# Column-sliced weight loading and splitting, and a later placement of the feed-forward memory stages in the last two attention trips and the tail

A Trainium2 kernel in raw Bass, reviewed for correctness before it was run.

## The reference

~~~python
import numpy as np
import jax
import jax.numpy as jnp
def _softmax(x, axis=-1):
    return jax.nn.softmax(x, axis=axis)
def _gelu(x):
    return jax.nn.gelu(x, approximate=True)
def _silu(x):
    return jax.nn.silu(x)
def _sigmoid(x):
    return jax.nn.sigmoid(x)
def _layernorm(x, axis=-1, eps=1e-05):
    m = jnp.mean(x, axis=axis, keepdims=True)
    v = jnp.var(x, axis=axis, keepdims=True)
    return (x - m) / jnp.sqrt(v + eps)
def _scatter_add(tgt, idx, src, axis=0):
    return tgt.at[idx].add(src)
def _segment_sum(src, seg, n):
    return jax.ops.segment_sum(src, seg, n)
kernel_name = 'mk_decoder_postln_d1_seqx_r8_3db201'
def setup_inputs(seed: int=0):
    np.random.seed(seed)
    _w = jnp.asarray
    def _rec_inputs():
        import jax
        import jax.numpy as jnp
        _rk = jax.random.key(seed)
        x = -0.0003929 + 0.9999 * jax.random.normal(jax.random.fold_in(_rk, 1), (16, 64, 512), jnp.float32)
        _lenS = 64 - jax.random.randint(jax.random.fold_in(_rk, 7), (16,), 0, max(1, 64 // 4) + 1, jnp.int32)
        _lenS2 = 64 - jax.random.randint(jax.random.fold_in(_rk, 8), (16,), 0, max(1, 64 // 4) + 1, jnp.int32)
        _ctx_1024P = jax.random.normal(jax.random.fold_in(_rk, 11), (16, 16, 128), jnp.float32)
        _ctx_1024c = jax.random.dirichlet(jax.random.fold_in(_rk, 511), 0.3 * jnp.ones((16,), jnp.float32), (16, 64))
        _ctx_1024t = jnp.einsum('bsk,bkd->bsd', _ctx_1024c, _ctx_1024P)
        _ctx_1024t = _ctx_1024t * jax.lax.rsqrt(jnp.mean(jnp.square(_ctx_1024t)) + 1e-12) * 0.953939
        ctx_1024 = -1.39393e-06 + 0.999914 * (_ctx_1024t + 0.3 * jax.random.normal(jax.random.fold_in(_rk, 611), (16, 64, 128), jnp.float32))
        return (x, ctx_1024)
    x, ctx_1024 = _rec_inputs()
    def _L0_attn_setup():
        import jax, jax.numpy as jnp
        import numpy as np
        import math
        B, L, D, H = (32, 64, 512, 32)
        HD = D // H
        key = jax.random.key(seed)
        ks = jax.random.split(key, 9)
        s = 1.0 / math.sqrt(D)
        return {'x': jax.random.normal(ks[0], (B, L, D), jnp.float32), 'Wq': jax.random.normal(ks[1], (D, D), jnp.float32) * s, 'bq': jax.random.normal(ks[2], (D,), jnp.float32) * s, 'Wk': jax.random.normal(ks[3], (D, D), jnp.float32) * s, 'bk': jax.random.normal(ks[4], (D,), jnp.float32) * s, 'Wv': jax.random.normal(ks[5], (D, D), jnp.float32) * s, 'bv': jax.random.normal(ks[6], (D,), jnp.float32) * s, 'Wo': jax.random.normal(ks[7], (D, D), jnp.float32) * s, 'bo': jax.random.normal(ks[8], (D,), jnp.float32) * s}
    _L0_attn_all = _L0_attn_setup()
    _L0_attn_in = {k: v for k, v in _L0_attn_all.items() if k in ('Wq', 'bq', 'Wk', 'bk', 'Wv', 'bv', 'Wo', 'bo')}
    del _L0_attn_all
    def _L0_xattn_setup():
        import jax, jax.numpy as jnp
        import numpy as np
        import math
        DIM_V = 64
        key = jax.random.key(seed)
        k1, k2, k3, k4, k5, k6 = jax.random.split(key, 6)
        B, C, N, M = (8, DIM_V, 512, 128)
        pcd_up = jax.random.normal(k1, (B, C, N), dtype=jnp.float32)
        pcd_down = jax.random.normal(k2, (B, C, M), dtype=jnp.float32)
        s = 1.0 / math.sqrt(C)
        Wq = jax.random.normal(k3, (C, C), dtype=jnp.float32) * s
        Wk = jax.random.normal(k4, (C, C), dtype=jnp.float32) * s
        Wv = jax.random.normal(k5, (C, C), dtype=jnp.float32) * s
        Wskip = jax.random.normal(k6, (C, C), dtype=jnp.float32) * s
        return {'pcd_up': pcd_up, 'pcd_down': pcd_down, 'Wq': Wq, 'Wk': Wk, 'Wv': Wv, 'Wskip': Wskip}
    _L0_xattn_all = _L0_xattn_setup()
    _L0_xattn_in = {k: v for k, v in _L0_xattn_all.items() if k in ('Wq', 'Wk', 'Wv', 'Wskip')}
    del _L0_xattn_all
    def _L0_ffn_setup():
        import jax, jax.numpy as jnp
        import numpy as np
        HID, BOT, RDIM, NSLOT, K, VB = (512, 64, 48, 128, 8, 32)
        TAU_LOW, TAU_HIGH, EARLY_EXIT = (0.5, 2.0, 0.05)
        def _uncertainty(h, Wu1, bu1, Wu2, bu2):
            var = jnp.var(h, axis=-1)
            log_var = jnp.log1p(var)
            norm_var = log_var / (jnp.mean(log_var) + 1e-06)
            learned = (jax.nn.gelu(h @ Wu1.T + bu1) @ Wu2.T + bu2)[..., 0]
            return jnp.clip(norm_var * 0.5 + jax.nn.sigmoid(learned) * 2.5, 0.0, 5.0)
        key = jax.random.key(seed)
        ks = jax.random.split(key, 12)
        B, S = (2, 256)
        return {'hidden_states': jax.random.normal(ks[0], (B, S, HID), dtype=jnp.float32), 'Wq': jax.random.normal(ks[1], (BOT, HID), dtype=jnp.float32) / np.sqrt(HID), 'Wr': jax.random.normal(ks[2], (RDIM, BOT), dtype=jnp.float32) / np.sqrt(BOT), 'aux_keys': jax.random.normal(ks[3], (NSLOT, BOT), dtype=jnp.float32) * 0.01, 'aux_values': jax.random.normal(ks[4], (NSLOT, HID), dtype=jnp.float32) * 0.02, 'Wvd': jax.random.normal(ks[5], (VB, HID), dtype=jnp.float32) * 0.1 / np.sqrt(HID), 'Wvu': jax.random.normal(ks[6], (HID, VB), dtype=jnp.float32) * 0.1 / np.sqrt(VB), 'Wu1': jax.random.normal(ks[7], (HID // 4, HID), dtype=jnp.float32) / np.sqrt(HID), 'bu1': jnp.zeros((HID // 4,), dtype=jnp.float32), 'Wu2': jax.random.normal(ks[8], (1, HID // 4), dtype=jnp.float32) * 0.01, 'bu2': jnp.zeros((1,), dtype=jnp.float32), 'gate_w1': jnp.float32(0.5), 'gate_bias': jnp.float32(-1.0), 'log_rel': jnp.zeros((NSLOT,), dtype=jnp.float32)}
    _L0_ffn_all = _L0_ffn_setup()
    _L0_ffn_in = {k: v for k, v in _L0_ffn_all.items() if k in ('Wq', 'Wr', 'aux_keys', 'aux_values', 'Wvd', 'Wvu', 'Wu1', 'bu1', 'Wu2', 'bu2', 'gate_w1', 'gate_bias', 'log_rel')}
    del _L0_ffn_all
    return {'x': x, 'ctx_1024': ctx_1024, 'L0_attn_Wq': _L0_attn_in['Wq'], 'L0_attn_bq': _L0_attn_in['bq'], 'L0_attn_Wk': _L0_attn_in['Wk'], 'L0_attn_bk': _L0_attn_in['bk'], 'L0_attn_Wv': _L0_attn_in['Wv'], 'L0_attn_bv': _L0_attn_in['bv'], 'L0_attn_Wo': _L0_attn_in['Wo'], 'L0_attn_bo': _L0_attn_in['bo'], 'L0_xattn_Wq': _L0_xattn_in['Wq'], 'L0_xattn_Wk': _L0_xattn_in['Wk'], 'L0_xattn_Wv': _L0_xattn_in['Wv'], 'L0_xattn_Wskip': _L0_xattn_in['Wskip'], 'L0_ffn_Wq': _L0_ffn_in['Wq'], 'L0_ffn_Wr': _L0_ffn_in['Wr'], 'L0_ffn_aux_keys': _L0_ffn_in['aux_keys'], 'L0_ffn_aux_values': _L0_ffn_in['aux_values'], 'L0_ffn_Wvd': _L0_ffn_in['Wvd'], 'L0_ffn_Wvu': _L0_ffn_in['Wvu'], 'L0_ffn_Wu1': _L0_ffn_in['Wu1'], 'L0_ffn_bu1': _L0_ffn_in['bu1'], 'L0_ffn_Wu2': _L0_ffn_in['Wu2'], 'L0_ffn_bu2': _L0_ffn_in['bu2'], 'L0_ffn_gate_w1': _L0_ffn_in['gate_w1'], 'L0_ffn_gate_bias': _L0_ffn_in['gate_bias'], 'L0_ffn_log_rel': _L0_ffn_in['log_rel']}
def reference(x, ctx_1024, L0_attn_Wq, L0_attn_bq, L0_attn_Wk, L0_attn_bk, L0_attn_Wv, L0_attn_bv, L0_attn_Wo, L0_attn_bo, L0_xattn_Wq, L0_xattn_Wk, L0_xattn_Wv, L0_xattn_Wskip, L0_ffn_Wq, L0_ffn_Wr, L0_ffn_aux_keys, L0_ffn_aux_values, L0_ffn_Wvd, L0_ffn_Wvu, L0_ffn_Wu1, L0_ffn_bu1, L0_ffn_Wu2, L0_ffn_bu2, L0_ffn_gate_w1, L0_ffn_gate_bias, L0_ffn_log_rel):
    import jax
    import jax.numpy as jnp
    def _L0_attn_ref(x, Wq, bq, Wk, bk, Wv, bv, Wo, bo):
        import jax, jax.numpy as jnp
        import numpy as np
        import math
        B, L, D, H = (32, 64, 512, 32)
        HD = D // H
        b, l, d = x.shape
        h, hd = (H, HD)
        q = (x @ Wq.T + bq).reshape(b, l, h, hd).transpose(0, 2, 1, 3)
        k = (x @ Wk.T + bk).reshape(b, l, h, hd).transpose(0, 2, 1, 3)
        v = (x @ Wv.T + bv).reshape(b, l, h, hd).transpose(0, 2, 1, 3)
        scores = jnp.einsum('bhqd,bhkd->bhqk', q, k) / math.sqrt(hd)
        causal = jnp.tril(jnp.ones((l, l), bool))
        scores = jnp.where(causal, scores, -jnp.inf)
        att = jax.nn.softmax(scores, axis=-1)
        out = jnp.einsum('bhqk,bhkd->bhqd', att, v)
        out = out.transpose(0, 2, 1, 3).reshape(b, l, d)
        return out @ Wo.T + bo
    def _L0_xattn_ref(pcd_up, pcd_down, Wq, Wk, Wv, Wskip):
        import jax, jax.numpy as jnp
        import numpy as np
        import math
        DIM_V = 64
        q = jnp.einsum('oc,bcn->bon', Wq, pcd_up)
        k = jnp.einsum('oc,bcm->bom', Wk, pcd_down)
        v = jnp.einsum('oc,bcm->bom', Wv, pcd_down)
        C = q.shape[1]
        scale = jnp.sqrt(jnp.asarray(C, dtype=q.dtype))
        energy = jnp.einsum('bcn,bcm->bnm', q, k) / scale
        attention = jax.nn.softmax(energy, axis=-1)
        x = jnp.einsum('bnm,bcm->bcn', attention, v)
        skip = jnp.einsum('oc,bcn->bon', Wskip, pcd_up)
        return skip + x
    def _L0_ffn_ref(hidden_states, Wq, Wr, aux_keys, aux_values, Wvd, Wvu, Wu1, bu1, Wu2, bu2, gate_w1, gate_bias, log_rel):
        import jax, jax.numpy as jnp
        import numpy as np
        HID, BOT, RDIM, NSLOT, K, VB = (512, 64, 48, 128, 8, 32)
        TAU_LOW, TAU_HIGH, EARLY_EXIT = (0.5, 2.0, 0.05)
        def _uncertainty(h, Wu1, bu1, Wu2, bu2):
            var = jnp.var(h, axis=-1)
            log_var = jnp.log1p(var)
            norm_var = log_var / (jnp.mean(log_var) + 1e-06)
            learned = (jax.nn.gelu(h @ Wu1.T + bu1) @ Wu2.T + bu2)[..., 0]
            return jnp.clip(norm_var * 0.5 + jax.nn.sigmoid(learned) * 2.5, 0.0, 5.0)
        query = hidden_states @ Wq.T
        rq = query @ Wr.T
        rk = aux_keys @ Wr.T
        router_scores = jnp.einsum('bsr,nr->bsn', rq, rk) / np.sqrt(RDIM) + log_rel
        top_scores, top_idx = jax.lax.top_k(router_scores, K)
        sel_keys = aux_keys[top_idx]
        attn = jnp.einsum('bsd,bskd->bsk', query, sel_keys) / np.sqrt(BOT) + log_rel[top_idx]
        w = jax.nn.softmax(attn, axis=-1)
        sel_vals = aux_values[top_idx]
        aux_out = jnp.einsum('bsk,bskh->bsh', w, sel_vals)
        aux_out = aux_out @ Wvd.T @ Wvu.T
        u = _uncertainty(hidden_states, Wu1, bu1, Wu2, bu2)
        u_norm = jnp.clip((u - TAU_LOW) / (TAU_HIGH - TAU_LOW), 0.0, 1.0)
        gate = jax.nn.sigmoid(gate_w1 * u_norm + gate_bias)
        gate = jnp.where(gate < EARLY_EXIT, 0.0, gate)
        return hidden_states + gate[..., None] * aux_out
    x = _layernorm(x + _L0_attn_ref(x, L0_attn_Wq, L0_attn_bq, L0_attn_Wk, L0_attn_bk, L0_attn_Wv, L0_attn_bv, L0_attn_Wo, L0_attn_bo), axis=-1)
    x = _layernorm(x + _L0_xattn_ref(x, ctx_1024, L0_xattn_Wq, L0_xattn_Wk, L0_xattn_Wv, L0_xattn_Wskip), axis=-1)
    x = _layernorm(x + _L0_ffn_ref(x, L0_ffn_Wq, L0_ffn_Wr, L0_ffn_aux_keys, L0_ffn_aux_values, L0_ffn_Wvd, L0_ffn_Wvu, L0_ffn_Wu1, L0_ffn_bu1, L0_ffn_Wu2, L0_ffn_bu2, L0_ffn_gate_w1, L0_ffn_gate_bias, L0_ffn_log_rel), axis=-1)
    return x
_drawn_inputs = setup_inputs
def setup_inputs(seed=0):
    import zlib
    import numpy as np
    out = dict(_drawn_inputs(seed))
    spreads = {'L0_ffn_bu1': (0.0, 2.0), 'L0_ffn_log_rel': (0.0, 2.0)}
    factors = {'L0_attn_bq': 5.279,
     'L0_attn_bk': 64.0,
     'L0_ffn_Wq': 54.25,
     'L0_ffn_Wr': 64.0,
     'L0_ffn_aux_keys': 53.96,
     'L0_ffn_aux_values': 52.602,
     'L0_ffn_Wvd': 53.147,
     'L0_ffn_Wvu': 52.101,
     'L0_ffn_Wu1': 64.0,
     'L0_ffn_Wu2': 64.0}
    for name, (base, spread) in spreads.items():
        noise = np.random.default_rng([zlib.crc32(name.encode()), seed]).standard_normal(out[name].shape)
        drawn = base * np.exp(spread * noise) if base else spread * noise
        out[name] = jnp.asarray(drawn.astype(out[name].dtype))
    for name, factor in factors.items():
        out[name] = (out[name] * factor).astype(out[name].dtype)
    return out
~~~

## The kernel before

This version passed the check below.

Parts that the change does not touch are left out, as marked.

~~~python
from contextlib import ExitStack
import numpy as np
import concourse.bass as bass
from concourse import mybir
F32 = mybir.dt.float32
F32R = mybir.dt.float32r
BF16 = mybir.dt.bfloat16
ALU = mybir.AluOpType
ACT = mybir.ActivationFunctionType
AX = mybir.AxisListType
P = 128
B, L, D = 16, 64, 512
H, HD = 32, 16
M = 128
BOT, RDIM, NSLOT, TOPK, VB, UH = 64, 48, 128, 8, 32, 128
NTOK = B * L
NT = NTOK // P
PB = P // L
KC = D // P
HG = D // P
HPG = P // HD
NP2 = H // 2
GT = 2
GW = GT * P
NG = NT // GT
VW = 2 * HD + 2
NF = 2 * NSLOT + UH
EPS = 1e-5
N_ROW = NF + UH + 3
SMALL = {"xq": (0, L, L), "xk": (L, L, L), "wr": (2 * L, RDIM, BOT), "wrt": (2 * L + BOT, BOT, RDIM),
         "akt": (2 * L + BOT + RDIM, BOT, NSLOT), "wvd": (2 * L + BOT + RDIM + NSLOT, P, KC * VB),
         "end": (2 * L + BOT + RDIM + NSLOT + KC * VB,)}
FAR = -1e30
TAKEN = -3e38
GELU_C = float(np.sqrt(2 / np.pi))
GELU_A = 0.044715
TAU_LOW, TAU_HIGH, EARLY_EXIT = 0.5, 2.0, 0.05
BUSY, QUIET = range(1, NT - 2), range(NT - 2, NT)
LAST_TWO = range(NT - 2, NT)
SHARED = (1, 2, 3)
TAIL = (slice(0, NT - 1), slice(NT - 1, NT))
SPLIT = ((0, 0), (0, 1), (1, 0))
def projection_fills(i):
    g = i // 2 + 1
    if i < 0 or g >= NG:
        return [None] * HG
    return [("K" if i % 2 == 0 else "Q", g, hg) for hg in range(HG)]
def tensor_units():
    units = [("K", 0, hg) for hg in range(HG)]
    units += [("Q", 0, hg) for hg in range(HG)] + [("G",), ("rk1",), ("V", 0), ("kk", 0), ("rk2",)]
    q = projection_fills(0)
    units += [("S", 0, 0), ("S", 0, 1), ("V", 1), ("T", 0, 0), ("kk", 1), ("T", 0, 1), ("a1",), ("PV", 0, 0), ("S", 0, 2),
              ("PV", 0, 1), ("S", 0, 3), ("vt", 0), ("U",), q[0], ("T", 0, 2), ("vt", 1), ("T", 0, 3), ("C", 0), q[1],
              ("C", 1), ("PV", 0, 2), ("PV", 0, 3), ("bo",), ("OT", 0), ("S", 1, 0), ("S", 1, 1), ("WO", 0), q[2]]
    for t in BUSY:
        u, w = t - 1, t - 2
        late, q = projection_fills(u)[3], projection_fills(t)
        units += [("F", w)] if w >= 0 else []
        units += [late, ("E", u, 0), ("T", t, 0), ("E", u, 1), ("T", t, 1), ("V", t + 1), ("PV", t, 0), ("S", t, 2),
                  ("PV", t, 1), ("S", t, 3), ("X", u, 0), q[0], ("T", t, 2), ("X", u, 1), ("T", t, 3), q[1], ("R", u),
                  ("PV", t, 2), ("PV", t, 3)]
        units += [("WT", w)] if w >= 0 else []
        units += [q[2], ("OT", t), ("S", t + 1, 0), ("HT", u), ("S", t + 1, 1), ("WO", t)]
    for t in QUIET:
        u, w = t - 1, t - 2
        units += [("F", w), projection_fills(u)[3]] if t == QUIET[0] else [("V", t), ("F", w)]
        units += [("S", t, 2), ("T", t, 0), ("E", u, 0), ("S", t, 3), ("T", t, 1), ("E", u, 1), ("PV", t, 0), ("PV", t, 1),
                  ("T", t, 2), ("X", u, 0), ("T", t, 3), ("PV", t, 2), ("X", u, 1), ("PV", t, 3), ("R", u)]
        if t + 1 < NT:
            units += [("S", t + 1, 0), ("OT", t), ("WO", t), ("S", t + 1, 1), ("HT", u), ("WT", w)]
        else:
            units += [("OT", t), ("AUX", 0), ("WO", t), ("HT", u), ("WT", w)]
    u = NT - 1
    units += [("AUX", 1), ("E", u, 0), ("E", u, 1), ("F", u - 1), ("X", u, 0), ("X", u, 1), ("R", u), ("WT", u - 1),
              ("AUX", 2), ("HT", u), ("mean",), ("AUX", 3), ("F", u), ("AUX", 4), ("AUX", 5), ("WT", u), ("AUX", 6),
              ("AUX", 7)]
    return units
BANKS = {"scores": (0, 1), "turned": (2, 3), "products": (4, 5), "opening": range(6),
         "memory": (6, 7, 1, 0)}
OPENING = [("K", 0, hg) for hg in range(HG)] + [("Q", 0, hg) for hg in range(HG)] + [("G",), ("rk1",), ("V", 0), ("kk", 0)]
CLASS_OF = {"S": "scores", "E": "scores", "R": "scores", "T": "turned", "X": "turned", "OT": "turned", "HT": "turned",
            "WT": "turned", "AUX": "memory", "rk2": "turned", "a1": "turned"}
def place_units(units):
    place, turn, uses = {}, {c: 0 for c in BANKS}, {}
    for key in units:
        if key[0] == "PV":
            continue
# ... lines 88 to 97 left out
def decoder_block(nc, a, out):
    units = tensor_units()
    place = place_units(units)
    with ExitStack() as ctx:
        def sb(name, shape, dt=F32):
            return ctx.enter_context(nc.sbuf_tensor(name, shape, dt))
        def sem(name):
            return ctx.enter_context(nc.semaphore(name))
        ps = [ctx.enter_context(nc.psum_tensor(f"bank{n}", [P, 512], F32)) for n in range(6)]
        o_ps = [ctx.enter_context(nc.psum_tensor(f"attn_out{n}", [P, 512], F32)) for n in range(2)]
# ... lines 108 to 178 left out
        wu1_raw, av_raw = pe2[:, 0], pe2[:, 1]
        wvu_raw = on[0:VB, :]
        fq = xs[0:BOT, 1, :]
        wt_cols = wt[:].rearrange("p t n -> p (t n)")
        small = wt_cols[:, 0:SMALL["end"][0]]
        xq_raw, xk_raw, wr_raw, wrt_raw, akt_raw, wvd_raw = (small[0:SMALL[n][1], SMALL[n][0]:SMALL[n][0] + SMALL[n][2]]
                                                             for n in ("xq", "xk", "wr", "wrt", "akt", "wvd"))
        wvd_raw = wvd_raw.rearrange("p (c n) -> p c n", c=KC)
        rk1 = wt_cols[0:RDIM, SMALL["end"][0]:SMALL["end"][0] + NSLOT]
        a1t, rkk = th[0:VB, :], fs[0:BOT, 0:2 * NSLOT]
        filled = [sem(f"filled{n}") for n in range(8)]
        drained = [sem(f"drained{n}") for n in range(8)]
        ld_w = {n: [sem(f"ld_{n}_{k}") for k in range(2)] for n in ("wk", "wq", "wv", "wo")}
        ld_x = sem("ld_x")
        ld_xs = [sem(f"ld_xs{n}") for n in range(2)]
        ld_bias = sem("ld_bias")
        ld_bo = sem("ld_bo")
        ld_small = sem("ld_small")
        ld_xa = sem("ld_xa")
        ld_ff = sem("ld_ff")
        ld_rows = sem("ld_rows")
        c_bd = sem("c_bd")
        c_ident = sem("c_ident")
        c_causal = sem("c_causal")
        c_norm = sem("c_norm")
# ... lines 204 to 237 left out
        N_XA, N_FF = PB + 1, 4
# ... lines 239 to 245 left out
            return drained[place[key][0]]
        def load_k_blocks(eng, t):
            g = t // GT
            for hg in range(HG):
                wait_drained(eng, ("K", g, hg))
            if t:
                wait_filled(eng, ("S", t - 1, HG - 1))
            else:
                eng.wait_ge(k_bd_zeroed, 1)
            for j in range(HPG):
                rows = slice(j * HD, (j + 1) * HD)
                eng.dma_start(k_bd[rows, :, j, :], kt[rows, g % 2, t % GT]).then_inc(k_bd_loaded, 16)
        block = ctx.enter_context(nc.Block())
        @block.sync
        def _(sp):
            def load_weight(name, raw):
                for k in range(2):
                    half = slice(k * KC // 2, (k + 1) * KC // 2)
                    sp.dma_start(raw[:, half, :], a[name + "_t"].rearrange("(c p) o -> p c o", p=P)[:, half, :]
                                 ).then_inc(ld_w[name][k], 16)
            def load_xt(g):
                if g:
                    sp.wait_ge(x_lo, g)
                if g == 2:
                    sp.wait_ge(w_lo["wo"], 2)
                    wait_filled(sp, ("bo",))
                sp.dma_start(x_raw[g], a["x_t"].rearrange("(c p) n -> p c n", p=P)[:, :, g * GW:(g + 1) * GW]
                             ).then_inc(ld_x, 16)
            def load_xs(t):
                if t == 1:
                    wait_filled(sp, ("C", 1))
                if t >= 2:
                    wait_filled(sp, ("R", t - 2))
                sp.dma_start(xs[:, t % 2, :], a["x"][t * P:(t + 1) * P, :]).then_inc(ld_xs[t % 2], 16)
            load_xt(0)
            load_weight("wk", w_raw[0])
            load_weight("wq", w_raw[1])
            sp.dma_start(bias_qkv[:].rearrange("p n c -> p (n c)"), a["bias_qkv"]).then_inc(ld_bias, 16)
            sp.dma_start(small, a["small"]).then_inc(ld_small, 16)
            sp.wait_ge(c_bd, 1)
            for b in range(PB):
                blk = slice(b * L, (b + 1) * L)
                sp.dma_start(bd_vs[blk, :, blk], a["xa_vs"].rearrange("r (k n) -> r k n", k=2)).then_inc(ld_xa, 16)
            sp.dma_start(fq, a["ff_wq"]).then_inc(ld_ff, 16)
            sp.dma_start(wvu_raw, a["ff_wvu_t"]).then_inc(ld_ff, 16)
            sp.wait_ge(w_lo["wk"], 2)
            load_weight("wv", w_raw[0])
            sp.wait_ge(w_lo["wq"], 2)
            load_xt(1)
            load_weight("wo", w_raw[1])
            sp.dma_start(ctx_raw, a["ctx"].rearrange("(t p) m -> p t m", p=P)).then_inc(ld_xa, 16)
            load_k_blocks(sp, 0)
            for k, name in enumerate(("ff_wu1_t", "ff_av_t")):
                sp.dma_start(pe2[:, k], a[name].rearrange("(c p) n -> p c n", p=P)).then_inc(ld_ff, 16)
            load_xs(0)
            sp.dma_start(bo_all[:], a["bo"].to_broadcast([P, D])).then_inc(ld_bo, 16)
            sp.dma_start(ff_rows[:], a["ff_rows"].to_broadcast([P, N_ROW])).then_inc(ld_rows, 16)
            for i in range(NT):
                if i + 1 < NT:
# ... lines 305 to 309 left out
            for t in range(NT):
                if t in LAST_TWO:
                    sp.wait_ge(last_ready, t - LAST_TWO[0] + 1)
                else:
                    sp.wait_ge(y_ready, t + 1)
                sp.dma_start(out[t * P:(t + 1) * P, :], h_all[:, t, :]).then_inc(stored, 16)
            sp.wait_ge(stored, 16 * NT)
        @block.gpsimd
        def _(pool):
            chain = [0]
            def link(ins):
                chain[0] += 1
                ins.then_inc(pool_chain, 1)
                pool.wait_ge(pool_chain, chain[0])
            nc.gpsimd.memset(bd_g[:], 0.0)
            nc.gpsimd.memset(bd_vs[:], 0.0).then_inc(c_bd, 1)
            link(nc.gpsimd.memset(ident[:], 0.0))
            link(nc.gpsimd.affine_select(out=ident[:], in_=ident[:], compare_op=ALU.not_equal, fill=1.0,
                                         base=0, pattern=[[-1, P]], channel_multiplier=1))
            nc.gpsimd.tensor_copy(ident_b[:], ident[:]).then_inc(c_ident, 1)
            nc.gpsimd.memset(norm_c[:, 0:1], EPS)
            nc.gpsimd.memset(norm_c[:, 1:2], EPS / 4)
            nc.gpsimd.memset(norm_c[:, 3:4], -1.0)
            nc.gpsimd.memset(norm_c[:, 2:3], -0.5).then_inc(c_norm, 1)
            def split_x(g):
                pool.wait_ge(x_hi, g + 1)
                nc.gpsimd.tensor_tensor(xt[g % 2][1][:], x_raw[g], xt[g % 2][0][:].bitcast(F32),
                                        ALU.subtract).then_inc(x_lo, 1)
            nc.gpsimd.memset(k_bd[:], 0.0).then_inc(k_bd_zeroed, 1)
            nc.gpsimd.memset(kk_bd[:], 0.0).then_inc(c_kk, 1)
            link(nc.gpsimd.memset(causal[:], 0.0))
            for b in range(PB):
                rows = causal[b * L:(b + 1) * L]
                nc.gpsimd.affine_select(out=rows, in_=rows, compare_op=ALU.is_ge, fill=FAR, base=0,
                                        pattern=[[0, HPG], [-1, L]], channel_multiplier=1).then_inc(c_causal, 1)
                pool.wait_ge(c_causal, b + 1)
            nc.gpsimd.memset(ones[:], 1.0).then_inc(c_ones, 1)
            pool.wait_ge(c_norm, 1)
            def split_weight(name, halves, raw):
                for c in range(KC):
                    pool.wait_ge(w_hi[name], c // 2 + 1)
                    last = nc.gpsimd.tensor_tensor(halves[1][:, c, :], raw[:, c, :], halves[0][:, c, :].bitcast(F32),
                                                   ALU.subtract)
                    if c % 2:
                        last.then_inc(w_lo[name], 1)
            def add_bias(t):
                pool.wait_ge(ld_xs[t % 2], 16 * (t // 2 + 1))
                if t == 0:
                    wait_drained(pool, ("bo",))
                nc.gpsimd.tensor_tensor(xs[:, t % 2, :], xs[:, t % 2, :], bo_all[:], ALU.add).then_inc(xb_ready, 1)
            def inv_std(n, t):
                eps = norm_c[:, 1:2] if n == 2 else norm_c[:, 0:1]
                pool.wait_ge(stat[n], t + 1)
                if n == 2 and t not in LAST_TWO:
                    nc.gpsimd.tensor_tensor(neg[:, t:t + 1], norm_c[:, 3:4], mv[:, n, t, 0:1], ALU.mult)
                link(nc.gpsimd.tensor_tensor(ve[:, n, t:t + 1], mv[:, n, t, 1:2], eps, ALU.add))
                nc.gpsimd.tensor_tensor(rs[:, n, t:t + 1], ve[:, n, t:t + 1], norm_c[:, 2:3],
                                        ALU.pow).then_inc(rstd[n], 1)
            split_x(1)
            pool.wait_ge(wu1_hi, 1)
            nc.gpsimd.tensor_tensor(cw[1][:, :, 2 * NSLOT:NF], wu1_raw, cw[0][:, :, 2 * NSLOT:NF].bitcast(F32),
                                    ALU.subtract).then_inc(wu1_lo, 1)
            split_weight("wo", wo, w_raw[1])
            for i in range(NT + 1):
# ... lines 374 to 381 left out
            for j in SHARED:
                wait_drained(pool, ("AUX", j))
                nc.gpsimd.tensor_tensor(h_all[:, j], gated[j - SHARED[0]], h_all[:, j], ALU.add).then_inc(shared_ready, 1)
            for t in range(NT):
                inv_std(2, t)
                if t not in LAST_TWO:
                    pool.wait_ge(rstd[2], t + 1)
                    nc.gpsimd.tensor_tensor(nb[:, t:t + 1], neg[:, t:t + 1], rs[:, 2, t:t + 1], ALU.mult
                                            ).then_inc(last_bias, 1)
        @block.scalar
        def _(act):
            def split_weight(name, halves, raw):
                for c in range(KC):
                    act.wait_ge(ld_w[name][c // 2], 16)
                    last = nc.scalar.copy(halves[0][:, c, :], raw[:, c, :])
                    if c % 2:
                        last.then_inc(w_hi[name], 1)
            def split_x(g):
                act.wait_ge(ld_x, 16 * (g + 1))
                if g >= 2:
                    wait_filled(act, ("V", GT * (g - 1) - 1))
                nc.scalar.copy(xt[g % 2][0][:], x_raw[g]).then_inc(x_hi, 1)
            def k_to_sbuf(g, hg):
                key = ("K", g, hg)
                wait_filled(act, key)
                if (g, hg) == (0, 0):
                    act.wait_ge(ld_bias, 16)
                if g >= 2 and hg == 0:
                    act.wait_ge(k_bd_loaded, 16 * HPG * GT * (g - 1))
                nc.scalar.activation(kt[:, g % 2, :, hg * PB:(hg + 1) * PB, :].rearrange("p t b k -> p t (b k)"),
                                     bank(key)[:, 0:GW].rearrange("p (t n) -> p t n", t=GT), ACT.Identity,
                                     bias=bias_qkv[:, 1, hg:hg + 1]).then_inc(is_drained(key), 1)
            def v_to_blocks(t):
# ... lines 415 to 418 left out
                if t >= 2:
                    act.wait_ge(pv_done, HG * (t - 1))
                for b in range(PB):
                    for h in range(2):
# ... lines 423 to 430 left out
            def probs_to_sbuf(t, hg):
                key, u = ("T", t, hg), HG * t + hg
                wait_filled(act, key)
                if u == 0:
                    act.wait_ge(x_lo, 2)
                if u >= 2:
                    act.wait_ge(pv_done, u - 1)
                nc.scalar.copy(pt[:, u % 2], bank(key)[:].rearrange("p (i q) -> p i q", i=4)
                               ).then_inc(is_drained(key), 1)
            def o_upper(t):
                key = ("OT", t)
                wait_filled(act, key)
                if t:
                    wait_filled(act, ("WO", t - 1))
                nc.scalar.copy(ot[0][:], bank(key)[:].rearrange("p (c q) -> p c q", c=KC)).then_inc(oh_ready, 1)
            def h_upper(u):
                key = ("HT", u)
                wait_filled(act, key)
                if u:
                    wait_filled(act, ("F", u - 1))
                nc.scalar.copy(ht[0][:], bank(key)[:].rearrange("p (c q) -> p c q", c=KC)).then_inc(hh_ready, 1)
            def exp_energy(u, j):
                key = ("E", u, j)
# ... lines 454 to 469 left out
            def gelu_square(w):
                wait_drained(act, ("F", w))
                nc.scalar.activation(sq[:], fs[:, 2 * NSLOT:NF], ACT.Square).then_inc(sq_ready, 1)
            def top8_exp(w):
                act.wait_ge(th_in, w + 1)
                nc.scalar.activation(th[:], sq[:], ACT.Tanh, scale=GELU_C).then_inc(th_ready, 1)
                act.wait_ge(am_ready, w + 1)
                if w:
                    wait_filled(act, ("WT", w - 1))
                nc.scalar.activation(wts[:], am[:], ACT.Exp, bias=amx[:, 1:2], accum_out=wsum[:, w:w + 1]
                                     ).then_inc(w_ready, 1)
            def weights_to_sbuf(w):
                key = ("WT", w)
                wait_filled(act, key)
                nc.scalar.copy(wt[:, w, :], bank(key)[:, 0:P]).then_inc(is_drained(key), 1)
            def log_variance(n):
                act.wait_ge(lv_in, n + 1)
# ... lines 487 to 497 left out
            act.wait_ge(ld_ff, 16 * N_FF)
            nc.scalar.copy(cw[0][:, :, 2 * NSLOT:NF], wu1_raw).then_inc(wu1_hi, 1)
            def c_upper(n):
                wait_filled(act, ("C", n))
# ... lines 502 to 528 left out
            for t in BUSY:
# ... lines 530 to 554 left out
                o_upper(t)
                h_upper(u)
                exp_scores(t + 1, 0)
                if t % 2 == 1 and (t + 1) // 2 + 1 < NG:
                    split_x((t + 1) // 2 + 1)
            for t in QUIET:
                u, w = t - 1, t - 2
                exp_scores(t, 1)
                if t == QUIET[0]:
                    fill(t - 1, 3)
                else:
                    v_to_blocks(t)
                probs_to_sbuf(t, 0)
                exp_scores(t, 2)
                exp_energy(u, 0)
                probs_to_sbuf(t, 1)
                exp_scores(t, 3)
                exp_energy(u, 1)
                probs_to_sbuf(t, 2)
                energy_to_sbuf(u, 0)
                probs_to_sbuf(t, 3)
                gelu_square(w)
                energy_to_sbuf(u, 1)
                o_upper(t)
                if t + 1 < NT:
                    exp_scores(t + 1, 0)
                top8_exp(w)
                h_upper(u)
                weights_to_sbuf(w)
            for n in range(2):
                exp_energy(NT - 1, n)
            for n in range(2):
                energy_to_sbuf(NT - 1, n)
            gelu_square(NT - 2)
            top8_exp(NT - 2)
            log_variance(0)
            weights_to_sbuf(NT - 2)
            log_variance(1)
            h_upper(NT - 1)
            def gate_tanh1(n):
                act.wait_ge(lrn_ready, TAIL[n].stop)
# ... lines 596 to 601 left out
            def gated_memory(n):
# ... lines 603 to 605 left out
                if n == 2:
                    act.wait_ge(pv_done, HG * NT)
                nc.scalar.activation(gated[n], bank(key)[:], ACT.Copy, scale=gs[:, SHARED[n]:SHARED[n] + 1]
                                     ).then_inc(is_drained(key), 1)
# ... lines 610 to 621 left out
            weights_to_sbuf(NT - 1)
            gate_tanh2(1)
            for j in range(LAST_TWO[0]):
                last_normalize(j)
        @block.vector
        def _(dve):
            chain = [0]
            def link(ins):
                chain[0] += 1
                ins.then_inc(dve_chain, 1)
                dve.wait_ge(dve_chain, chain[0])
            def split_weight(name, halves, raw):
                for c in range(KC):
                    dve.wait_ge(w_hi[name], c // 2 + 1)
                    last = nc.vector.tensor_tensor(halves[1][:, c, :], raw[:, c, :], halves[0][:, c, :].bitcast(F32),
                                                   ALU.subtract)
                    if c % 2:
                        last.then_inc(w_lo[name], 1)
            def q_to_sbuf(g, hg):
                key = ("Q", g, hg)
                wait_filled(dve, key)
                nc.vector.tensor_scalar(qt[:, hg, :], bank(key)[:, 0:GW], bias_qkv[:, 0, hg:hg + 1], None,
                                        ALU.add).then_inc(is_drained(key), 1)
            def shift_scores(t, hg):
                key, u = ("S", t, hg), HG * t + hg
                scores = bank(key)[:].rearrange("p (h k) -> p h k", h=HPG)
                wait_filled(dve, key)
                nc.vector.tensor_reduce(smax[:, u % 2], scores, AX.X, ALU.max).then_inc(smax_ready, 1)
                if u >= 2:
                    wait_filled(dve, ("T", (u - 2) // HG, (u - 2) % HG))
                dve.wait_ge(smax_ready, u + 1)
                nc.vector.tensor_tensor(pr[:, u % 2], scores, smax[:, u % 2].unsqueeze(2).to_broadcast([P, HPG, L]),
                                        ALU.subtract).then_inc(is_drained(key), 1)
            def norm_outputs(t, half):
                dve.wait_ge(pv_done, HG * t + 2 * half + 2)
                if t:
                    wait_filled(dve, ("OT", t - 1))
                link(nc.vector.reciprocal(o_rden[:, half], o_view[half][:, :, 2 * HD:VW]))
                nc.vector.tensor_tensor(on[:, half * D // 2:(half + 1) * D // 2].rearrange("p (n h d) -> p n h d", h=2, d=HD),
# ... lines 661 to 663 left out
            def o_lower(t):
                key = ("OT", t)
                dve.wait_ge(oh_ready, t + 1)
                nc.vector.tensor_tensor(ot[1][:], bank(key)[:].rearrange("p (c q) -> p c q", c=KC),
                                        ot[0][:].bitcast(F32), ALU.subtract).then_inc(is_drained(key), 1)
            def h_lower(u):
                key = ("HT", u)
                dve.wait_ge(hh_ready, u + 1)
                nc.vector.tensor_tensor(ht[1][:], bank(key)[:].rearrange("p (c q) -> p c q", c=KC),
                                        ht[0][:].bitcast(F32), ALU.subtract).then_inc(is_drained(key), 1)
            def statistics(n, t, rows):
                link(nc.vector.bn_stats(st[:, n, t, :], rows))
# ... lines 676 to 689 left out
            def norm2_start(u):
                wait_filled(dve, ("R", u))
                statistics(1, u, bank(("R", u))[:])
            def norm2_end(u):
                normalize(1, u, h_all[:, u], bank(("R", u))[:]).then_inc(is_drained(("R", u)), 1)
            def energy_max(u, j):
                key = ("E", u, j)
                wait_filled(dve, key)
                link(nc.vector.tensor_reduce(emax[:, j], bank(key)[:].rearrange("p (k m) -> p k m", k=4), AX.X, ALU.max))
                nc.vector.tensor_scalar(enb[:, j], emax[:, j], -L ** -0.5, None, ALU.mult).then_inc(e_max, 1)
            def energy_norm(u, j):
                wait_drained(dve, ("E", u, j))
                link(nc.vector.reciprocal(erd[:, j], esum[:, j]))
                nc.vector.tensor_tensor(pe2[:, j], pe2[:, j], erd[:, j].unsqueeze(2).to_broadcast([P, 4, M]),
                                        ALU.mult).then_inc(e_norm, 1)
            def memory_scores(w):
                key = ("F", w)
                wait_filled(dve, key)
                if w == 0:
                    dve.wait_ge(ld_rows, 16)
                    nc.vector.tensor_scalar(hgate_c[:], gate_c, 0.5, None, ALU.mult).then_inc(hgate_ready, 1)
                else:
                    dve.wait_ge(th_ready, w)
                nc.vector.tensor_tensor(fs[:], bank(key)[:, 0:NF], bias_f, ALU.add).then_inc(is_drained(key), 1)
            def top8(w):
                router = fs[:, 0:NSLOT]
                wait_drained(dve, ("F", w))
# ... lines 717 to 722 left out
                link(nc.vector.tensor_reduce(amx[:, 0:1], am[:], AX.X, ALU.max))
                nc.vector.tensor_scalar(amx[:, 1:2], amx[:, 0:1], -1.0, None, ALU.mult).then_inc(am_ready, 1)
            def uncertainty_in(w):
                dve.wait_ge(sq_ready, w + 1)
                link(nc.vector.tensor_scalar(sq[:], sq[:], GELU_A, 1.0, ALU.mult, ALU.add))
                nc.vector.tensor_tensor(sq[:], sq[:], fs[:, 2 * NSLOT:NF], ALU.mult).then_inc(th_in, 1)
            def uncertainty_out(w):
                dve.wait_ge(th_ready, w + 1)
                link(nc.vector.scalar_tensor_tensor(th[:], th[:], 1.0, fs[:, 2 * NSLOT:NF], ALU.add, ALU.mult))
# ... lines 732 to 736 left out
            last.then_inc(v_bd_zeroed, 1)
            dve.wait_ge(x_hi, 1)
            nc.vector.tensor_tensor(xt[0][1][:], x_raw[0], xt[0][0][:].bitcast(F32), ALU.subtract).then_inc(x_lo, 1)
            split_weight("wk", wk, w_raw[0])
            split_weight("wq", wq, w_raw[1])
# ... lines 742 to 787 left out
            for n in range(2):
                dve.wait_ge(c_hi, n + 1)
                nc.vector.tensor_tensor(cw[1][:, 2 * n:2 * n + 2, 0:2 * NSLOT],
                                        bank(("C", n))[:].rearrange("p (c n) -> p c n", c=2),
                                        cw[0][:, 2 * n:2 * n + 2, 0:2 * NSLOT].bitcast(F32),
                                        ALU.subtract).then_inc(is_drained(("C", n)), 1)
            norm_outputs(0, 1)
            wait_filled(dve, ("bo",))
# ... lines 796 to 800 left out
            for t in BUSY:
# ... lines 802 to 822 left out
                if w >= 0:
                    uncertainty_out(w)
                norm_outputs(t, 1)
                norm2_end(u)
                fill(t, 2)
                o_lower(t)
                shift_scores(t + 1, 0)
                h_lower(u)
                shift_scores(t + 1, 1)
            for t in QUIET:
                u, w = t - 1, t - 2
                norm1_start(u)
                if t == QUIET[0]:
                    memory_scores(w)
                else:
                    shift_scores(t, 1)
                    h_lower(w)
                norm1_end(u)
                if t == QUIET[0]:
                    fill(t - 1, 3)
                shift_scores(t, 2)
                if t > QUIET[0]:
                    memory_scores(w)
                energy_max(u, 0)
                shift_scores(t, 3)
                energy_max(u, 1)
                energy_norm(u, 0)
                norm_outputs(t, 0)
                energy_norm(u, 1)
                norm_outputs(t, 1)
                norm2_start(u)
                o_lower(t)
                if t + 1 < NT:
                    shift_scores(t + 1, 0)
                norm2_end(u)
                uncertainty_in(w)
                top8(w)
                uncertainty_out(w)
            u, w = NT - 1, NT - 2
            norm1_start(u)
            h_lower(w)
            norm1_end(u)
            for n in range(2):
                energy_max(u, n)
            for n in range(2):
                energy_norm(u, n)
            memory_scores(w)
            uncertainty_in(w)
            top8(w)
            def hidden_variance(n):
                var, inv = mv[:, 1, TAIL[n], 1], rs[:, 1, TAIL[n]]
                link(nc.vector.tensor_tensor(vh[:, 0, TAIL[n]], var, inv, ALU.mult))
                nc.vector.tensor_tensor(vh[:, 1, TAIL[n]], vh[:, 0, TAIL[n]], inv, ALU.mult).then_inc(lv_in, 1)
            hidden_variance(0)
            norm2_start(u)
# ... lines 878 to 881 left out
            def gate_middle(n):
# ... lines 883 to 888 left out
                link(nc.vector.tensor_scalar(g[:, 4], g[:, 4], 1.0 / (TAU_HIGH - TAU_LOW), 0.0, ALU.mult, ALU.max))
                nc.vector.tensor_scalar(g[:, 5], g[:, 4], 1.0, None, ALU.min).then_inc(g_mid, 1)
            def gate_end(n):
                g, part = ga[:, :, TAIL[n]], gs[:, TAIL[n]]
# ... lines 893 to 896 left out
                link(nc.vector.scalar_tensor_tensor(g[:, 9], g[:, 8], EARLY_EXIT, g[:, 8], ALU.is_ge, ALU.mult))
                nc.vector.scalar_tensor_tensor(part, part, 0.5, g[:, 9], ALU.mult, ALU.mult).then_inc(gates_ready, 1)
                dve.wait_ge(gates_ready, n + 1)
            def add_memory(j):
# ... lines 901 to 909 left out
            def last_sums(j):
                if j in SHARED:
                    dve.wait_ge(shared_ready, j - SHARED[0] + 1)
                else:
                    wait_drained(dve, ("AUX", j))
                nc.vector.bn_stats(st[:, 2, j, :], h_all[:, j]).then_inc(f_sums, 1)
            def last_moments(j):
# ... lines 917 to 942 left out
        def _(pe):
# ... lines 944 to 948 left out
            def end(key, ins):
                ins.then_inc(filled[place[key][0]], 1)
            def product(out_ap, left, right, operand_waits=None):
                for n, (lh, rh) in enumerate(SPLIT):
                    for c in range(KC):
                        if operand_waits:
                            operand_waits(lh, rh, c)
                        ins = nc.tensor.matmul(out_ap, left(lh, c), right(rh, c), start=(n == 0 and c == 0),
                                               stop=(n == len(SPLIT) - 1 and c == KC - 1))
                return ins
            def project(key):
                kind, g, hg = key
                w = wk if kind == "K" else wq
                name = "wk" if kind == "K" else "wq"
                b = begin(key)
                def operand_waits(w_half, x_half, c):
                    if w_half == x_half == 0 and c == 0:
                        pe.wait_ge(x_hi, g + 1)
                    if x_half == 1 and c == 0:
                        pe.wait_ge(x_lo, g + 1)
                    if g == 0 and c % 2 == 0 and (w_half or not x_half):
                        pe.wait_ge((w_hi, w_lo)[w_half][name], c // 2 + 1)
                end(key, product(b[:, 0:GW], lambda s, c: w[s][:, c, hg * P:(hg + 1) * P],
                                 lambda s, c: xt[g % 2][s][:, c, :], operand_waits if hg == 0 else None))
            def values(t):
                key, g = ("V", t), t // GT
                b = begin(key)
                if t == 0:
                    pe.wait_ge(w_lo["wv"], 2)
                pe.wait_ge(x_lo, g + 1)
                end(key, product(b[:], lambda s, c: xt[g % 2][s][:, c, (t % GT) * P:(t % GT + 1) * P],
                                 lambda s, c: wv[s][:, c, :]))
            def scores(t, hg):
                key, g = ("S", t, hg), t // GT
                b = begin(key)
                if (t, hg) == (0, 0):
# ... lines 985 to 995 left out
                end(key, last)
            def turn(key, source, n, rows=None):
                b = begin(key)
                for k in range(n):
# ... lines 1000 to 1014 left out
            def out_projection(t):
                key = ("WO", t)
                b = begin(key)
                if t == 0:
                    pe.wait_ge(w_lo["wo"], 2)
                wait_drained(pe, ("OT", t))
                end(key, product(b[:], lambda s, c: ot[s][:, c, :], lambda s, c: wo[s][:, c, :]))
            def energies(u, j):
# ... lines 1023 to 1043 left out
            def memory(u):
                key = ("F", u)
                b = begin(key)
                wait_drained(pe, ("HT", u))
                if u == 0:
                    pe.wait_ge(wu1_lo, 1)
                end(key, product(b[:, 0:NF], lambda s, c: ht[s][:, c, :], lambda s, c: cw[s][:, c, :]))
            def weight_products(key):
# ... lines 1052 to 1086 left out
                elif kind == "bo":
                    pe.wait_ge(ld_bias, 16)
                    pe.wait_ge(ld_w["wo"][0], 16)
                    pe.wait_ge(ld_w["wo"][1], 16)
                    for c in range(KC):
                        last = nc.tensor.matmul(b[:], bias_qkv[:, 2, c:c + 1].to_broadcast([P, P]), w_raw[1][:, c, :],
                                                start=(c == 0), stop=(c == KC - 1))
                end(key, last)
            for key in units:
# ... lines 1096 to 1135 left out
                elif kind == "AUX":
                    b = begin(key)
                    if key[1] < 2:
                        pe.wait_ge(o_ready, 2 * (NT - 1) + key[1] + 1)
                    wait_drained(pe, ("WT", key[1]))
                    end(key, nc.tensor.matmul(b[:], wt[:, key[1], :], u_val[:], start=True, stop=True))
                else:
                    weight_products(key)
def kernel(x, ctx_1024, L0_attn_Wq, L0_attn_bq, L0_attn_Wk, L0_attn_bk, L0_attn_Wv, L0_attn_bv, L0_attn_Wo, L0_attn_bo,
# ... lines 1145 to 1149 left out
    def turned(m):
        return np.asarray(m).T
    def columns(v):
        return np.asarray(v).reshape(KC, P).T
    def row(v):
# ... lines 1155 to 1177 left out
    aps = {name: nc.dram_tensor("in_" + name, v.shape, F32, kind="ExternalInput").ap() for name, v in arrays.items()}
    out = nc.dram_tensor("out", (NTOK, D), F32, kind="ExternalOutput").ap()
# ... lines 1180 to 1183 left out
~~~

## The change

The weights are now loaded and split into high and low halves by output-column slices: four for `wk`, two for the others. The first projections can then start when their own columns are ready. In the two quiet trips the memory matmul `F`, its top-8 and GELU work and the `WT` transpose move later, to places where each engine has slack. `norm2_end` also runs ahead of the next score shift, and `AUX 1` runs after the last `R`.

~~~diff
--- before.py
+++ after.py
@@ -34,8 +34,9 @@
 TAKEN = -3e38
 GELU_C = float(np.sqrt(2 / np.pi))
 GELU_A = 0.044715
 TAU_LOW, TAU_HIGH, EARLY_EXIT = 0.5, 2.0, 0.05
+PARTS = {"wk": HG, "wq": 2, "wv": 2, "wo": 2}
 BUSY, QUIET = range(1, NT - 2), range(NT - 2, NT)
 LAST_TWO = range(NT - 2, NT)
 SHARED = (1, 2, 3)
 TAIL = (slice(0, NT - 1), slice(NT - 1, NT))
@@ -62,17 +63,19 @@
         units += [("WT", w)] if w >= 0 else []
         units += [q[2], ("OT", t), ("S", t + 1, 0), ("HT", u), ("S", t + 1, 1), ("WO", t)]
     for t in QUIET:
         u, w = t - 1, t - 2
-        units += [("F", w), projection_fills(u)[3]] if t == QUIET[0] else [("V", t), ("F", w)]
-        units += [("S", t, 2), ("T", t, 0), ("E", u, 0), ("S", t, 3), ("T", t, 1), ("E", u, 1), ("PV", t, 0), ("PV", t, 1),
-                  ("T", t, 2), ("X", u, 0), ("T", t, 3), ("PV", t, 2), ("X", u, 1), ("PV", t, 3), ("R", u)]
+        units += [projection_fills(u)[3]] if t == QUIET[0] else [("V", t)]
+        units += [("S", t, 2), ("T", t, 0), ("E", u, 0), ("S", t, 3), ("T", t, 1), ("E", u, 1), ("PV", t, 0)]
+        units += [("F", w)]
+        units += [("WT", w - 1)] if t > QUIET[0] else []
+        units += [("PV", t, 1), ("T", t, 2), ("X", u, 0), ("T", t, 3), ("PV", t, 2), ("X", u, 1), ("PV", t, 3), ("R", u)]
         if t + 1 < NT:
-            units += [("S", t + 1, 0), ("OT", t), ("WO", t), ("S", t + 1, 1), ("HT", u), ("WT", w)]
+            units += [("S", t + 1, 0), ("OT", t), ("WO", t), ("S", t + 1, 1), ("HT", u)]
         else:
             units += [("OT", t), ("AUX", 0), ("WO", t), ("HT", u), ("WT", w)]
     u = NT - 1
-    units += [("AUX", 1), ("E", u, 0), ("E", u, 1), ("F", u - 1), ("X", u, 0), ("X", u, 1), ("R", u), ("WT", u - 1),
+    units += [("E", u, 0), ("E", u, 1), ("F", u - 1), ("X", u, 0), ("X", u, 1), ("R", u), ("AUX", 1), ("WT", u - 1),
               ("AUX", 2), ("HT", u), ("mean",), ("AUX", 3), ("F", u), ("AUX", 4), ("AUX", 5), ("WT", u), ("AUX", 6),
               ("AUX", 7)]
     return units
 BANKS = {"scores": (0, 1), "turned": (2, 3), "products": (4, 5), "opening": range(6),
@@ -187,9 +190,9 @@
         rk1 = wt_cols[0:RDIM, SMALL["end"][0]:SMALL["end"][0] + NSLOT]
         a1t, rkk = th[0:VB, :], fs[0:BOT, 0:2 * NSLOT]
         filled = [sem(f"filled{n}") for n in range(8)]
         drained = [sem(f"drained{n}") for n in range(8)]
-        ld_w = {n: [sem(f"ld_{n}_{k}") for k in range(2)] for n in ("wk", "wq", "wv", "wo")}
+        ld_w = {n: [sem(f"ld_{n}_{k}") for k in range(PARTS[n])] for n in PARTS}
         ld_x = sem("ld_x")
         ld_xs = [sem(f"ld_xs{n}") for n in range(2)]
         ld_bias = sem("ld_bias")
         ld_bo = sem("ld_bo")
@@ -254,15 +257,18 @@
                 eng.wait_ge(k_bd_zeroed, 1)
             for j in range(HPG):
                 rows = slice(j * HD, (j + 1) * HD)
                 eng.dma_start(k_bd[rows, :, j, :], kt[rows, g % 2, t % GT]).then_inc(k_bd_loaded, 16)
+        def columns(name, k):
+            width = D // PARTS[name]
+            return slice(k * width, (k + 1) * width)
         block = ctx.enter_context(nc.Block())
         @block.sync
         def _(sp):
             def load_weight(name, raw):
-                for k in range(2):
-                    half = slice(k * KC // 2, (k + 1) * KC // 2)
-                    sp.dma_start(raw[:, half, :], a[name + "_t"].rearrange("(c p) o -> p c o", p=P)[:, half, :]
+                for k in range(PARTS[name]):
+                    cols = columns(name, k)
+                    sp.dma_start(raw[:, :, cols], a[name + "_t"].rearrange("(c p) o -> p c o", p=P)[:, :, cols]
                                  ).then_inc(ld_w[name][k], 16)
             def load_xt(g):
                 if g:
                     sp.wait_ge(x_lo, g)
@@ -287,9 +293,9 @@
                 blk = slice(b * L, (b + 1) * L)
                 sp.dma_start(bd_vs[blk, :, blk], a["xa_vs"].rearrange("r (k n) -> r k n", k=2)).then_inc(ld_xa, 16)
             sp.dma_start(fq, a["ff_wq"]).then_inc(ld_ff, 16)
             sp.dma_start(wvu_raw, a["ff_wvu_t"]).then_inc(ld_ff, 16)
-            sp.wait_ge(w_lo["wk"], 2)
+            sp.wait_ge(w_lo["wk"], PARTS["wk"])
             load_weight("wv", w_raw[0])
             sp.wait_ge(w_lo["wq"], 2)
             load_xt(1)
             load_weight("wo", w_raw[1])
@@ -345,14 +351,13 @@
                 pool.wait_ge(c_causal, b + 1)
             nc.gpsimd.memset(ones[:], 1.0).then_inc(c_ones, 1)
             pool.wait_ge(c_norm, 1)
             def split_weight(name, halves, raw):
-                for c in range(KC):
-                    pool.wait_ge(w_hi[name], c // 2 + 1)
-                    last = nc.gpsimd.tensor_tensor(halves[1][:, c, :], raw[:, c, :], halves[0][:, c, :].bitcast(F32),
-                                                   ALU.subtract)
-                    if c % 2:
-                        last.then_inc(w_lo[name], 1)
+                for k in range(PARTS[name]):
+                    cols = columns(name, k)
+                    pool.wait_ge(w_hi[name], k + 1)
+                    nc.gpsimd.tensor_tensor(halves[1][:, :, cols], raw[:, :, cols], halves[0][:, :, cols].bitcast(F32),
+                                            ALU.subtract).then_inc(w_lo[name], 1)
             def add_bias(t):
                 pool.wait_ge(ld_xs[t % 2], 16 * (t // 2 + 1))
                 if t == 0:
                     wait_drained(pool, ("bo",))
@@ -390,13 +395,12 @@
                                             ).then_inc(last_bias, 1)
         @block.scalar
         def _(act):
             def split_weight(name, halves, raw):
-                for c in range(KC):
-                    act.wait_ge(ld_w[name][c // 2], 16)
-                    last = nc.scalar.copy(halves[0][:, c, :], raw[:, c, :])
-                    if c % 2:
-                        last.then_inc(w_hi[name], 1)
+                for k in range(PARTS[name]):
+                    cols = columns(name, k)
+                    act.wait_ge(ld_w[name][k], 16)
+                    nc.scalar.copy(halves[0][:, :, cols], raw[:, :, cols]).then_inc(w_hi[name], 1)
             def split_x(g):
                 act.wait_ge(ld_x, 16 * (g + 1))
                 if g >= 2:
                     wait_filled(act, ("V", GT * (g - 1) - 1))
@@ -563,25 +567,30 @@
                 if t == QUIET[0]:
                     fill(t - 1, 3)
                 else:
                     v_to_blocks(t)
+                    top8_exp(w - 1)
                 probs_to_sbuf(t, 0)
                 exp_scores(t, 2)
                 exp_energy(u, 0)
                 probs_to_sbuf(t, 1)
                 exp_scores(t, 3)
                 exp_energy(u, 1)
+                if t > QUIET[0]:
+                    weights_to_sbuf(w - 1)
                 probs_to_sbuf(t, 2)
                 energy_to_sbuf(u, 0)
                 probs_to_sbuf(t, 3)
                 gelu_square(w)
                 energy_to_sbuf(u, 1)
                 o_upper(t)
                 if t + 1 < NT:
                     exp_scores(t + 1, 0)
-                top8_exp(w)
+                else:
+                    top8_exp(w)
                 h_upper(u)
-                weights_to_sbuf(w)
+                if t + 1 == NT:
+                    weights_to_sbuf(w)
             for n in range(2):
                 exp_energy(NT - 1, n)
             for n in range(2):
                 energy_to_sbuf(NT - 1, n)
@@ -630,14 +639,13 @@
                 chain[0] += 1
                 ins.then_inc(dve_chain, 1)
                 dve.wait_ge(dve_chain, chain[0])
             def split_weight(name, halves, raw):
-                for c in range(KC):
-                    dve.wait_ge(w_hi[name], c // 2 + 1)
-                    last = nc.vector.tensor_tensor(halves[1][:, c, :], raw[:, c, :], halves[0][:, c, :].bitcast(F32),
-                                                   ALU.subtract)
-                    if c % 2:
-                        last.then_inc(w_lo[name], 1)
+                for k in range(PARTS[name]):
+                    cols = columns(name, k)
+                    dve.wait_ge(w_hi[name], k + 1)
+                    nc.vector.tensor_tensor(halves[1][:, :, cols], raw[:, :, cols], halves[0][:, :, cols].bitcast(F32),
+                                            ALU.subtract).then_inc(w_lo[name], 1)
             def q_to_sbuf(g, hg):
                 key = ("Q", g, hg)
                 wait_filled(dve, key)
                 nc.vector.tensor_scalar(qt[:, hg, :], bank(key)[:, 0:GW], bias_qkv[:, 0, hg:hg + 1], None,
@@ -831,38 +839,40 @@
                 shift_scores(t + 1, 1)
             for t in QUIET:
                 u, w = t - 1, t - 2
                 norm1_start(u)
-                if t == QUIET[0]:
-                    memory_scores(w)
-                else:
+                if t > QUIET[0]:
                     shift_scores(t, 1)
                     h_lower(w)
                 norm1_end(u)
                 if t == QUIET[0]:
                     fill(t - 1, 3)
+                else:
+                    uncertainty_in(w - 1)
+                    top8(w - 1)
+                    uncertainty_out(w - 1)
                 shift_scores(t, 2)
-                if t > QUIET[0]:
-                    memory_scores(w)
                 energy_max(u, 0)
                 shift_scores(t, 3)
                 energy_max(u, 1)
                 energy_norm(u, 0)
                 norm_outputs(t, 0)
+                memory_scores(w)
                 energy_norm(u, 1)
                 norm_outputs(t, 1)
                 norm2_start(u)
                 o_lower(t)
+                norm2_end(u)
                 if t + 1 < NT:
                     shift_scores(t + 1, 0)
-                norm2_end(u)
-                uncertainty_in(w)
-                top8(w)
-                uncertainty_out(w)
+                else:
+                    uncertainty_in(w)
+                    top8(w)
             u, w = NT - 1, NT - 2
             norm1_start(u)
             h_lower(w)
             norm1_end(u)
+            uncertainty_out(w - 1)
             for n in range(2):
                 energy_max(u, n)
             for n in range(2):
                 energy_norm(u, n)
@@ -960,17 +970,16 @@
                 kind, g, hg = key
                 w = wk if kind == "K" else wq
                 name = "wk" if kind == "K" else "wq"
                 b = begin(key)
+                part = hg * PARTS[name] // HG
                 def operand_waits(w_half, x_half, c):
-                    if w_half == x_half == 0 and c == 0:
-                        pe.wait_ge(x_hi, g + 1)
-                    if x_half == 1 and c == 0:
-                        pe.wait_ge(x_lo, g + 1)
-                    if g == 0 and c % 2 == 0 and (w_half or not x_half):
-                        pe.wait_ge((w_hi, w_lo)[w_half][name], c // 2 + 1)
+                    if c == 0 and w_half == 0:
+                        pe.wait_ge((x_hi, x_lo)[x_half], g + 1)
+                    if c == 0 and x_half == 0:
+                        pe.wait_ge((w_hi, w_lo)[w_half][name], part + 1)
                 end(key, product(b[:, 0:GW], lambda s, c: w[s][:, c, hg * P:(hg + 1) * P],
-                                 lambda s, c: xt[g % 2][s][:, c, :], operand_waits if hg == 0 else None))
+                                 lambda s, c: xt[g % 2][s][:, c, :], operand_waits))
             def values(t):
                 key, g = ("V", t), t // GT
                 b = begin(key)
                 if t == 0:
~~~

## The check

The check is the build for the chip, then a run in the instruction-level simulator with its race detector on. The run must end, and the outputs must be finite and agree with the reference within bounds. The ways it can end:

A. it passes
B. a data race: two accesses to the same memory (SBUF, PSUM or DRAM) that nothing orders, a PSUM bank conflict among them
C. a semaphore race: a wait that different increments can meet, or an increment or clear that is not ordered with a wait and can change what the wait sees
D. deadlock or hang: instructions wait on each other for ever, whether the build finds the cycle, the simulator stops, or the run times out
E. NaN or inf turns up in an output or on the way
F. wrong values: finite, but they differ from the reference by more than the check allows
G. a read of memory that was never written or still holds another tile's data, or an access out of bounds
H. the build refuses the kernel: no space, an operand or instruction that the hardware rules do not allow, or a check of the builder such as low-precision accumulation
I. the chip stops the program with an error

## The review, before the run

Sizes used throughout: NT = 8, KC = HG = 4, QUIET = 6, 7.

**Weight slices.** `PARTS` gives `wk` four slices of 128 columns and the other weights two of 256.
- `project` uses `part = hg * PARTS[name] // HG`, giving 0,1,2,3 for `wk` and 0,0,1,1 for `wq`. The columns `hg * P:(hg + 1) * P` lie inside that slice.
- Over `SPLIT`, the waits at c == 0 are x_hi and w_hi for (0,0), x_lo for (0,1) and w_lo for (1,0). Every `hg` now waits, so no head group reads an unsplit slice.
- ACT alone increments `w_hi`. DVE or Pool increments `w_lo` after waiting `k + 1`.
- `w_raw[0]` is reloaded after `sp.wait_ge(w_lo["wk"], PARTS["wk"])`, i.e. 4. The visible waits of 2 on wq, wv and wo still mean "all slices".
- The bo product waits both `ld_w["wo"]` semaphores, which cover the whole raw weight.
- Strided slices of one tensor are now written and read at the same time, but their bytes are disjoint. The passing version already does this with `cw[1]`: Pool and DVE fill different columns.

**Unit coverage.** F4, F5, F6, F7 and WT4, WT5, WT6, WT7 each appear once. On DVE, `uncertainty_in`, `top8` and `uncertainty_out` for 4 run in t = 7. For 5, the first two end t = 7 and `uncertainty_out(w - 1)` runs in the tail. ACT has `top8_exp` and `weights_to_sbuf` once each for 4, 5 and 6.

**Banks.** `place_units` derives places from the order, so each fill waits for the drain of the use before it in its bank, which for the two-bank classes in these trips is two uses back in the class.
- F4 needs E50 drained (`exp_energy(5, 0)` on ACT). V7 needs F4 drained (`memory_scores(4)` in t = 6). F5 needs E60 drained (`exp_energy(6, 0)` on ACT).
- Turned, t = 7: T70, T71, WT4, T72, X60, T73, X61, OT7, HT6, WT5. X60 needs WT4 drained, and ACT does `weights_to_sbuf(4)` before `probs_to_sbuf(7,2)`. T72 needs only T71. WT5 needs `o_lower(7)`. X71 in the tail needs WT5, drained at the end of ACT's t = 7.
- Scores: order unchanged. S(7,1) reuses the bank of R5, and `norm2_end(5)` now drains it sooner.
- AUX1 still waits for o_ready 16.

**Possible cycles.** In t = 7 DVE blocks in `uncertainty_out(4)` on th_ready 5. ACT reaches `top8_exp(4)` after `exp_scores(7,1)` and `v_to_blocks(7)`. The first needs `shift_scores(7,1)`, already passed. The second needs V7 and pv_done 24, both available. DVE has already done `uncertainty_in(4)` and `top8(4)`, so this closes.
`top8_exp(5)` needs th_in 6 and am_ready 6, both from the end of DVE's t = 7, and WT4 filled. `h_upper(6)` follows it, and DVE's `h_lower(6)` is later. WT4 needs only `top8_exp(4)` and T70's drain.

**Single buffers.**
- `fs`: `memory_scores(5)` follows `uncertainty_out(4)` on DVE and waits th_ready 5, hence after `gelu_square(4)`. `memory_scores(6)` follows `uncertainty_out(5)`.
- `sq`: `gelu_square(5)` waits for F5 drained, and DVE's `memory_scores(5)` drains it only after waiting th_ready 5, which Tanh 4 raises.
- `th`: Tanh 5 waits th_in 6, and `uncertainty_in(5)` follows `uncertainty_out(4)`. Tanh 6 likewise follows `uncertainty_out(5)`.
- `am`, `amx`: `top8(5)` follows `uncertainty_in(5)`, whose sq_ready 6 comes from `gelu_square(5)`, after Exp 4 on ACT.
- `wts`: Exp 5 waits for WT4 filled.
- `ht`: `h_upper(5)` waits for F4, `h_upper(6)` for F5.

**Numerics and legality.** The arithmetic is the same on other slices, with three-dimensional access patterns already used for `wu1`. Two more semaphores are needed. The Trainium skill (main guide) gives 256 per core, and the declarations shown are far below that.

**Least trusted place.** The `wk` count went from 2 to 4. A leftover wait of 2 in the lines not shown would be too weak and would make a race. The only visible reuse of the `wk` raw buffer is guarded correctly.

Chances: A 88, B 4, C 1, D 4, E 0.5, F 1, G 0.5, H 1, I 0.
Forecast: A

## The result

The version passed the check.

## Which parts matter

Each of these was run through the same check:

- the change without its part at lines 291 to 398 (from `sp.wait_ge(w_lo["wk"], 2)`) of the kernel before: failed with a data race ("RaceCondition: Single-core race (core 0) / READ(h_all) without proper synchronization with prior op WRITE(h_all) that updates ld_wk_1 to 16, but this READ only waited on ld_wk_1 >= 0. The prior op is SDMA packets on HWDGE queue of SP (qSPDynamicHW) engines 0,1,2,3,4,5,6,7,8,9,10,11,12,13,14,15 (#2 on engine 0). / Prior Instruction I-54 :  SP DMACopy out=[dt.float32@h_all_set+128:[[4096, 128], [512, 4], [1, 128]]] in=[dt.float32@in_wk_t_set+128:[[512, 128], [65536, 4], [1, 128]]] queue=qSPDynamicHW mode=Copy oob_is_err=True cce_op=AluOpType.bypass single_")
- the change without its part at lines 851 to 972 (from `energy_norm(u, 1)`) of the kernel before: failed with a data race ("RaceCondition: Single-core race (core 0) / READ(wk0) without proper synchronization with prior op WRITE(wk0) which is Activation instruction #4, but this READ is only synchronized with Activation instructions through #3. / Prior Instruction I-408 : ACT TensorCopy wait:S[ld_wk_2]>=16 out=[dt.float32r@wk0_set+256:[[2048, 128], [512, 4], [1, 128]]] in=[dt.float32@h_all_set+256:[[4096, 128], [512, 4], [1, 128]]]  update:S[wk_hi]++1")

## Why

The change rests on one agreement. Where each stage waits for one slice alone, as for `wk` and `wq`, the DMA, the ACT copy, the low-half subtraction and the PE wait must all cut the weight along the same axis into the same slices. Two runs with a part left out show this for the ACT copy and for the PE wait.

**Raw weight to ACT copy.** Each slice has its own semaphore from `for k in range(PARTS[n])`. The new copy pairs `act.wait_ge(ld_w[name][k], 16)` with `raw[:, :, cols]`, the bytes that DMA wrote. The DMA page of the Trainium skill says all data has landed only at the full 16.

Without the part holding this loop, the run failed with a race on `h_all`. The write was wk slice 1: offset 128, four chunks, width 128. The read had "only waited on ld_wk_1 >= 0". The message as printed does not name the reader. The old code fits: at c = 0 it waits for `ld_w[name][0]` and then reads `raw[:, 0, :]`, all 512 columns, of which that semaphore now covers 128.

**High half to PE.** `part = hg * PARTS[name] // HG` gives 0, 1, 2, 3 for wk and 0, 0, 1, 1 for wq. The columns `hg * P:(hg + 1) * P` lie inside that slice. `operand_waits` is now passed for every `hg`, and each product waits for `part + 1` on `w_hi` and, in its (1, 0) pass, on `w_lo`.

Without the part holding these waits, the run failed with a race on `wk0`. ACT's #4 writes offset 256, which is slice 2, after ld_wk_2. The read was ordered only through #3. The old waits were given to `hg == 0` alone and reached at most `w_hi` 2, so they covered slices 0 and 1. Columns 256 to 383 had no wait.

**Reuse of the raw buffer.** `w_raw[0]` takes wv after `sp.wait_ge(w_lo["wk"], PARTS["wk"])`, a count of 4. A leftover 2 would let the wv DMA overwrite slices 2 and 3 while the split may still be reading them. That slip alone was not run. The first run above also restored this wait, but reported an earlier-stage race.

**Feed-forward moves.** The order on each engine, together with the semaphore waits, keeps the single buffers safe.
- `fs`: `memory_scores(5)` follows `uncertainty_out(4)` on DVE. `memory_scores(6)` follows the tail's `uncertainty_out(w - 1)`, with w = 6.
- `wts`: `top8_exp(5)` waits for WT4 filled before its Exp.
- `th`: Tanh 5 waits for `th_in` 6, incremented in `uncertainty_in(5)`, after `uncertainty_out(4)`.

In the turned banks of t = 7 the order is T70, T71, WT4, T72, X60. X60 takes WT4's bank, and ACT runs `weights_to_sbuf(w - 1)` before `probs_to_sbuf(t, 2)`.

For progress in t = 7, DVE runs `uncertainty_in(4)` and `top8(4)`, then waits in `uncertainty_out(4)`. ACT reaches `top8_exp(4)` after `exp_scores(7, 1)` and `v_to_blocks(7)`, which need nothing later than that point on DVE. Had DVE put `uncertainty_out(4)` ahead of `shift_scores(7, 1)`, it would wait on a Tanh that ACT reaches only after scores DVE had not yet shifted. Not run.

**What stays open.** The second left-out part spans DVE moves as well as the PE waits, and only the first race was reported. Neither run isolates the feed-forward order. For that, the evidence is the full pass and the reading above.

## On a chip

No run on a chip is shown. The PSUM page of the Trainium skill says a bank collision between engines raises an error at run time, and the reordered bank uses rely on the `filled` and `drained` semaphores in the code to prevent it. Whether the new order is faster is not shown at all.

## The review in hindsight

The forecast was right. The deciding step was the comparison of slice and reader: `part` was worked out for both weights, and "Every `hg` now waits, so no head group reads an unsplit slice." The second left-out run failed exactly where that stops being true.

There is a real gap. The review says "ACT alone increments `w_hi`" but never checks what each ACT copy reads against the `ld_w` semaphore it waits for. The first left-out run failed on that edge. It could be closed by reading `act.wait_ge(ld_w[name][k], 16)` beside `raw[:, :, cols]` and the DMA's `[:, :, cols]`.

The place named as least trusted, a leftover wait of 2 for wk, was a sensible choice. No run isolates it. The first run shows that the axis of the slices matters as well as the count: the old ACT loop had two semaphore indices that still exist, yet each of its reads spanned all four slices.

The turned-bank order and the closing of the DVE and ACT wait in t = 7 were counted out and agree with the pass.

## What to carry to other kernels

When a load is cut along another axis, check every later stage for the bytes it reads against the slice its wait covers: an old index can still name a valid semaphore and yet cover only part of the read. Check also that each consumer of a slice is covered by a wait for it on its engine, its own or an earlier one, since a wait made once by the first consumer covered only the first two slices here. Where a consumer waits for one slice alone, give each slice in flight its own DMA semaphore and wait for the full 16, counting 16 more for each reuse of the semaphore.
